# A change to a kernel

A Trainium2 kernel in raw Bass. Each change is traced through the code before it is run; then its result is given, and at the end why.

## The inputs

From the reference program:

~~~python
kernel_name = 'mk_flamingo_gated_d1_seqx_r8_6fd95e'
~~~

The reference program's inputs, by name, type and shape:

~~~text
x: float32 [32, 56, 256]
ctx_1024: float32 [32, 1500, 128]
mask_BxS2_bf1: bool [32, 1500]
g_xattn: float32 [1]
g_ffn: float32 [1]
L0_xattn_Wq: float32 [256, 2048]
L0_xattn_Wk: float32 [128, 1024]
L0_xattn_Wv: float32 [128, 1024]
L0_xattn_Wo: float32 [2048, 256]
L0_ffn_gate_w: float32 [8, 256]
L0_ffn_router_bias: float32 [8]
L0_ffn_W1: float32 [8, 256, 176]
L0_ffn_W3: float32 [8, 256, 176]
L0_ffn_W2: float32 [8, 176, 256]
L0_ffn_sw1: float32 [352, 256]
L0_ffn_sw3: float32 [352, 256]
L0_ffn_sw2: float32 [256, 352]
~~~

## The kernel

This version passes the check below. Parts that the changes do not touch are left out, as marked.

~~~python
from contextlib import ExitStack
import concourse.bass as bass
from concourse import mybir
F32, F16, BF16, U8 = mybir.dt.float32, mybir.dt.float16, mybir.dt.bfloat16, mybir.dt.uint8
ACT = mybir.ActivationFunctionType
ALU = mybir.AluOpType
AX = mybir.AxisListType
B, T, D = 32, 56, 256
S, DV = 1500, 128
H, KV, DH = 16, 8, 128
E, TOPK, INTER, NSH = 8, 2, 176, 352
NC = 12
SP = S // NC
Q = H * T
NQ = Q // 128
HALF = Q // 2
NSEG, SEG = 3, S // 3
GB = 8
G = B // GB
GT = GB * T
NT, TT = 4, GT // 4
KD = D // 128
HID = E * INTER + NSH
NH = -(-HID // 128)
# ... lines 25 to 29 left out
WS = 64.0
NS = 256.0
LOW = 32
NPB = 4
LAG = 3
SEG_SLOTS = [(), (2, 3), (0, 2), (0, 2), (0, 2), (0, 2), (0, 2, 3), (0, 2), (0, 2), (0, 2, 3), (0,), ()]
OUT_SLOTS, MAX_SLOT, ROW_SLOTS = ((4, 1), (5, 1)), (11, 0), ((11, 2), (11, 3))
KEY_STEPS = {(0, 0): ("ct", 0), (0, 2): ("mask", 0), (1, 2): ("ct", 1), (2, 2): ("mask", 1), (3, 2): ("ct", 2),
             (4, 2): ("mask", 2), (6, 2): ("c", 0)}
# ... lines 39 to 45 stand in the diff
        for slot in SEG_SLOTS[k] if has_next else ():
            plan[k][slot].append(("seg", n))
            n += 1
    assert n == (N_SEG if has_next else 0)
    if has_next:
        plan[MAX_SLOT[0]][MAX_SLOT[1]].append(("max", 0))
        for j, (k, slot) in enumerate(ROW_SLOTS):
# ... lines 53 to 57 left out
def build(nc, x, ctx, ctxT, mask, maskT, g_xattn, g_ffn, wqT, wkT, wvT, wo, gateT, rbias, w1, w3, w2, ident, pick,
          expand, before, low, out):
    with ExitStack() as stack:
# ... lines 61 to 64 left out
        def sem(name):
            return stack.enter_context(nc.semaphore(name))
        sc_ps = [ps(f"sc_ps{i}", [128, 2, 512], F32) for i in range(2)]
        o_ps = ps("o_ps", [128, 2, 512], F32)
        a_ps = ps("a_ps", [128, 2, 512], F32)
        m_hl = [sb(f"m_{p}", [128, KD, H, 128], F16) for p in ("hi", "lo")]
        n_hl = [sb(f"n_{p}", [128, H, D], F16) for p in ("hi", "lo")]
        w1_hl = [sb(f"w1_{p}", [128, KD, NH * 128], F16) for p in ("hi", "lo")]
        w3_hl = [sb(f"w3_{p}", [128, KD, NH * 128], F16) for p in ("hi", "lo")]
        w2_hl = [sb(f"w2_{p}", [128, NH, D], F16) for p in ("hi", "lo")]
        gate_sb = sb("gate_sb", [128, KD, E], F32)
        bias_sb = sb("bias_sb", [128, E], F32)
        id_sb = sb("id_sb", [128, 128], F32)
        pick_sb = sb("pick_sb", [128, NQ, 128], BF16)
        expand_sb = sb("expand_sb", [128, NH * 128], F16)
# ... lines 80 to 84 left out
        low_rows = sb("low_rows", [64, 1], F32)
        q_all = sb("q_all", [128, GB, 2, Q], F16)
        q_st = sb("q_st", [128, 2, 2, Q], F16)
# ... lines 88 to 94 left out
        mask_b = sb("mask_b", [128, S], BF16)
        mask_c = sb("mask_c", [128, 2, NC], F32)
        shift_m = sb("shift_m", [128, 128], BF16)
        shift_b = sb("shift_b", [128, 2, Q], F32)
        p_f = sb("p_f", [128, 2, Q], F32)
# ... lines 100 to 102 left out
        v_f = p_f[:, 1, :].rearrange("p (u n) -> p u n", u=2)
        maxes = sb("maxes", [128, NQ, NSEG], F32)
        neg_max = sb("neg_max", [128, NQ], F32)
        neg_pad = sb("neg_pad", [128, 128], F32)
        max_hi = sb("max_hi", [64, 128], BF16)
        den = sb("den", [128, NQ], F32)
        rden = sb("rden", [128, NQ], F32)
        o_f = sb("o_f", [128, NQ, DV], F32)
        xg = sb("xg", [128, NT, D], F32)
        xn = sb("xn", [128, NT, D], F32)
# ... lines 113 to 118 stand in the diff
        var_eps = sb("var_eps", [128, NT], F32)
        sd = sb("sd", [128, NT], F32)
        rstd = sb("rstd", [128, NT], F32)
        r_exp = sb("r_exp", [128, NT, E], F32)
        r_one = sb("r_one", [128, NT, E], F32)
        score = sb("score", [128, NT, E], F32)
        sel = sb("sel", [128, NT, E], F32)
# ... lines 126 to 130 left out
        g_pad = sb("g_pad", [128, NT, 128], F32)
        g_hi = sb("g_hi", [64, GT], F16)
        g_t = sb("g_t", [128, GT], F16)
# ... lines 134 to 161 left out
        a_used = sem("a_used")
        neg_ready = sem("neg_ready")
        o_ready = sem("o_ready")
# ... lines 165 to 170 stand in the diff
        ln_rstd = sem("ln_rstd")
        xn_ready = sem("xn_ready")
        xt_full = sem("xt_full")
        xt_hi_ready = sem("xt_hi_ready")
        xt_ready = sem("xt_ready")
        q_full = sem("q_full")
        q_hi_ready = sem("q_hi_ready")
        q_ready = sem("q_ready")
        proj_full = sem("proj_full")
        proj_copied = sem("proj_copied")
        proj_back = sem("proj_back")
        x2_ready = sem("x2_ready")
        logits_full = sem("logits_full")
        r_exp_ready = sem("r_exp_ready")
        r_step = sem("r_step")
        gate_ready = sem("gate_ready")
# ... lines 187 to 192 stand in the diff
        h_used = sem("h_used")
        y_ready = sem("y_ready")
        stored = sem("stored")
        room1 = q_all[:].rearrange("p b u q -> p (b u q)").bitcast(F32)
        room2 = keys[:].rearrange("p u n -> p (u n)").bitcast(F32)
        wq_f = room1[:, 0:H * D].rearrange("p (h n) -> p h n", h=H)
        wk_f = room1[:, H * D:H * D + KV * DV].rearrange("p (h n) -> p h n", h=KV)
        wo_f = room2[:, 0:H * D].rearrange("p (h n) -> p h n", h=H)
        wv_f = room2[:, H * D:H * D + KV * DV].rearrange("p (h n) -> p h n", h=KV)
        w1_f = room1[:, 0:KD * HID].rearrange("p (k n) -> p k n", k=KD)
# ... lines 203 to 208 stand in the diff
        def mix_out(n):
            h = n % H
            return [(m_hl[p][:, :, h, :] if n < H else n_hl[p][:, h, :]) for p in range(2)], \
                (WS / DH ** 0.5 if n < H else NS)
        def mix_ps(n):
            b = banks[n % 4][:, 0:2 * 128]
            return b.rearrange("p (k n) -> p k n", k=KD) if n < H else b
# ... lines 216 to 221 stand in the diff
            def run(g):
                half = g * (GB // 2)
                per_batch(g, 0, 0, half, True, False)
                with eng.Fori(0, (GB - 2) // 2) as r:
                    per_batch(g, r * 2 + 1, 1, half + r, False, False)
                    per_batch(g, r * 2 + 2, 0, half + r + 1, False, False)
                per_batch(g, GB - 1, 1, half + (GB // 2 - 1), False, True)
            return run
        block = stack.enter_context(nc.Block())
        @block.sync
        def _(sp):
# ... lines 233 to 236 left out
            sp.dma_start(id_sb[:, :], ident).then_inc(consts_in, 16)
            sp.dma_start(pick_sb[:, :, :], pick).then_inc(consts_in, 16)
            sp.dma_start(expand_sb[:, :], expand).then_inc(consts_in, 16)
            sp.dma_start(before_sb[:, :], before).then_inc(consts_in, 16)
            sp.dma_start(gate_sb[:, :, :], gateT.rearrange("(k p) e -> p k e", k=KD)).then_inc(consts_in, 16)
# ... lines 242 to 244 left out
            sp.dma_start(low_rows[:, :], low).then_inc(consts_in, 16)
            sp.wait_ge(mix_used, H)
            sp.dma_start(w1_f, w1.rearrange("(k p) n -> p k n", k=KD)).then_inc(w13_in, 16)
            sp.dma_start(w3_f, w3.rearrange("(k p) n -> p k n", k=KD)).then_inc(w13_in, 16)
            sp.wait_ge(mix_used, 2 * H)
            sp.dma_start(w2_f[:, 0:NH - 1, :], w2[0:(NH - 1) * 128, :].rearrange("(t p) n -> p t n", p=128)
                         ).then_inc(w2_in, 16)
            sp.dma_start(w2_f[0:HLAST, NH - 1, :], w2[(NH - 1) * 128:HID, :]).then_inc(w2_in, 16)
            def batch(g, i, u, v, first, last):
                b = g * GB + i
                sp.wait_ge(split_done, b * 2 + 1)
                sp.dma_start(ct_f[:, :], ctxT[bass.ds(b, 1)].rearrange("b d s -> (b d) s")).then_inc(ctx_in, 16)
# ... lines 257 to 262 left out
                sp.wait_ge(q_ready, g * H + H)
# ... lines 264 to 267 left out
            run = body_loop(sp, batch)
# ... lines 269 to 271 left out
        def _(pool):
            pool.sem_inc(split_done, 1)
            nc.gpsimd.memset(w1_hl[0][:, :, HID:], 0.0).then_inc(zeroed, 1)
            nc.gpsimd.memset(w1_hl[1][:, :, HID:], 0.0).then_inc(zeroed, 1)
            nc.gpsimd.memset(w3_hl[0][:, :, HID:], 0.0).then_inc(zeroed, 1)
            nc.gpsimd.memset(w3_hl[1][:, :, HID:], 0.0).then_inc(zeroed, 1)
            nc.gpsimd.memset(g_t[:, :], 0.0).then_inc(zeroed, 1)
# ... lines 279 to 284 left out
            def split_ct(b, u):
                pool.wait_ge(ct_hi_ready, b * NSEG + NSEG)
                nc.gpsimd.tensor_tensor(ct[u][1], ct_f[:, :], ct[u][0], ALU.subtract).then_inc(split_done, 1)
# ... lines 288 to 291 left out
            def batch(g, i, u, v, first, last):
                b = g * GB + i
                for k in range(NC):
                    pool.wait_ge(p_f_ready, b * NC + k + 1)
                    nc.gpsimd.tensor_tensor(p_hl[0:SP, k % NPB, 1, :], p_f[0:SP, k % 2, :], p_hl[0:SP, k % NPB, 0, :],
                                            ALU.subtract).then_inc(p_ready, 1)
# ... lines 298 to 301 left out
            run = body_loop(pool, batch)
# ... lines 303 to 307 left out
        def _(act):
            act.sem_inc(stored, 16)
            act.wait_ge(consts_in, 16 * N_CONSTS)
            nc.scalar.activation(gates_th[:, :], gates_in[:, :], ACT.Tanh).then_inc(th_ready, 1)
            for n in range(N_MIX):
                (hi, _), scale = mix_out(n)
                act.wait_ge(mix_made, n + 1)
                nc.scalar.activation(hi, mix_ps(n), ACT.Copy, scale=scale).then_inc(mix_hi, 1)
            act.wait_ge(w13_in, 32)
            nc.scalar.activation(w1_hl[0][:, :, 0:HID], w1_f, ACT.Copy, scale=WS).then_inc(w_hi, 1)
            nc.scalar.activation(w3_hl[0][:, :, 0:HID], w3_f, ACT.Copy, scale=WS).then_inc(w_hi, 1)
# ... lines 319 to 330 stand in the diff
                    act.wait_ge(ctx_in, b * 64 + 64)
                    if not first:
                        act.wait_ge(scored, b * NC - NC + 1)
                at = slice(s * SEG, (s + 1) * SEG)
                nc.scalar.activation(ct[u][0][:, at], ct_f[:, at], ACT.Copy).then_inc(ct_hi_ready, 1)
            def split_c(b, u, first):
                if not first:
                    act.wait_ge(summed, b * NC - NC)
                nc.scalar.activation(cv[u][0:SP, :, 0:DV], c_f[0:SP, :, :], ACT.Copy).then_inc(c_hi_ready, 1)
            def masks(b, u, s):
# ... lines 341 to 344 left out
                at = slice(s * SEG, (s + 1) * SEG)
                nc.scalar.activation(mask_b[:, at], mask_u8[:, at], ACT.Copy, scale=-MASKED, bias=MASKED
                                     ).then_inc(mask_ready, 1)
            def out_turn(b, j, turn, a):
                lo, hi = (0, 512) if j == 0 else (512, Q)
                act.wait_ge(a_full, turn)
                nc.scalar.activation(q_all[:, bass.ds(b[1], 1), 0, lo:hi].rearrange("p b q -> p (b q)"),
                                     a_ps[:, a, 0:hi - lo], ACT.Copy).then_inc(ot_hi, 1)
            def batch(g, i, u, v, first, last):
                b = g * GB + i
                plan = turn_plan(not last, not first)
                turn, base = [0], turns_before(g, i)
                def fill(k, slots):
                    for kind, j in sum([plan[k][slot] for slot in slots], []):
                        turn[0] += 1
                        if kind == "out":
                            out_turn((b, i - 1), j, base + turn[0], (turn[0] - 1) % 2)
                def next_keys(k, step):
                    kind, s = KEY_STEPS.get((k, step), ("", 0)) if not last else ("", 0)
                    if kind == "ct":
                        split_ct(b + 1, 1 - u, first, s)
                    elif kind == "mask":
                        masks(b + 1, 1 - u, s)
# ... lines 368 to 373 stand in the diff
                    act.wait_ge(shifted, n + 1)
                    if not (first and k < NPB):
                        act.wait_ge(summed, n - NPB + 1)
                    scores = sc_ps[k % 2][0:SP, :, 0:HALF]
# ... lines 378 to 380 left out
                    if not (first and k < 2):
                        act.wait_ge(p_ready, n - 1)
                    nc.scalar.activation(p_f[0:SP, k % 2, :].rearrange("p (a n) -> p a n", a=2), scores,
# ... lines 384 to 412 stand in the diff
                for j in range(NH):
                    act.wait_ge(h_full, g * NH + j + 1)
                    if j >= 2:
# ... lines 416 to 424 stand in the diff
            dve.sem_inc(neg_ready, 1)
            nc.vector.memset(shift_m[:, :], 0.0).then_inc(zeroed_dve, 1)
            nc.vector.memset(neg_pad[:, :], 0.0).then_inc(zeroed_dve, 1)
            nc.vector.memset(nothing[:, 4:5], 0.0)
            nc.vector.memset(g_pad[:, :, :], 0.0).then_inc(zeroed_dve, 1)
            dve.wait_ge(zeroed_dve, 3)
            nc.vector.memset(g_pad[:, :, E:E + 1], 1.0).then_inc(zeroed_dve, 1)
            dve.wait_ge(th_ready, 1)
            nc.vector.tensor_scalar(gates[:, 0:1], gates_th[:, 0:1], 1 / NS, None, ALU.mult).then_inc(gates_ready, 1)
            nc.vector.tensor_scalar(gates[:, 1:2], gates_th[:, 1:2], 1 / WS, None, ALU.mult).then_inc(gates_ready, 1)
# ... lines 435 to 439 left out
            nc.vector.memset(w2_f[HLAST:128, NH - 1, :], 0.0).then_inc(zeroed_w2, 1)
            for n, (w, f) in enumerate(((w1_hl, w1_f), (w3_hl, w3_f))):
                dve.wait_ge(w_hi, n + 1)
                nc.vector.scalar_tensor_tensor(w[1][:, :, 0:HID], f, WS, w[0][:, :, 0:HID], ALU.mult, ALU.subtract
                                               ).then_inc(w_ready, 1)
            dve.wait_ge(w_hi, 3)
            nc.vector.scalar_tensor_tensor(w2_hl[1][:, :, :], w2_f, WS, w2_hl[0][:, :, :], ALU.mult, ALU.subtract
                                           ).then_inc(w_ready, 1)
            dve.wait_ge(gates_ready, 2)
            dve.wait_ge(zeroed_dve, 4)
# ... lines 450 to 458 stand in the diff
                for t in range(NT):
                    s = nc.vector.bn_aggr(mv[0:TT, t, :], stats[0:TT, t, :])
                s.then_inc(ln_step, 1)
                dve.wait_ge(ln_step, n * 3 + 2)
                nc.vector.tensor_scalar(var_eps[0:TT, :], mv[0:TT, :, 1], EPS, None, ALU.add).then_inc(ln_step, 1)
                dve.wait_ge(ln_sd, n + 1)
# ... lines 465 to 484 stand in the diff
            def negate(b, turn):
                dve.wait_ge(a_used, turn)
                nc.vector.tensor_reduce(neg_max[:, :], maxes[:, :, :], AX.X, ALU.max, negate=True).then_inc(dve_m, 1)
                dve.wait_ge(dve_m, m_of(b) + 1)
# ... lines 489 to 503 stand in the diff
                six = o_ps[:, 0:2, 0:3 * VC].rearrange("p a (j n) -> p a j n", j=3)
                one = [o_ps[:, 0, 3 * VC:], o_ps[:, 1, 3 * VC:3 * VC + VC - CUT]]
                nc.vector.tensor_scalar(den[:, 0:6].rearrange("p (a j) -> p a j", a=2), six[:, :, :, DV], 1e-30, None,
                                        ALU.max)
                nc.vector.tensor_scalar(den[:, 6:7], one[1][:, DV - CUT:VC - CUT], 1e-30, None, ALU.max).then_inc(dve_o, 1)
                dve.wait_ge(dve_o, b * 2 + 1)
                nc.vector.reciprocal(rden[:, :], den[:, :]).then_inc(dve_o, 1)
                dve.wait_ge(dve_o, b * 2 + 2)
                for a in range(2):
                    nc.vector.tensor_tensor(o_f[:, 3 * a:3 * a + 3, :], six[:, a, :, 0:DV],
                                            rden[:, 3 * a:3 * a + 3].unsqueeze(2).broadcast_to([128, 3, DV]), ALU.mult)
                nc.vector.tensor_scalar(o_f[:, 6, 0:CUT], one[0], rden[:, 6:7], None, ALU.mult)
                nc.vector.tensor_scalar(o_f[:, 6, CUT:DV], one[1][:, 0:DV - CUT], rden[:, 6:7], None, ALU.mult
                                        ).then_inc(o_ready, 1)
            def out_turn(b, i, j, a):
                lo, hi = (0, 512) if j == 0 else (512, Q)
                dve.wait_ge(ot_hi, b * N_O + j + 1)
                nc.vector.tensor_tensor(q_all[:, bass.ds(i, 1), 1, lo:hi].rearrange("p b q -> p (b q)"),
                                        a_ps[:, a, 0:hi - lo],
                                        q_all[:, bass.ds(i, 1), 0, lo:hi].rearrange("p b q -> p (b q)"),
                                        ALU.subtract).then_inc(a_used, 1)
            def add_shift(b, k, u, turns):
                dve.wait_ge(scored, b * NC + k + 2)
                if k == 0:
                    dve.wait_ge(a_used, turns)
                halves = sc_ps[k % 2][0:SP, :, 0:HALF]
# ... lines 530 to 545 stand in the diff
                b = g * GB + i
                plan = turn_plan(not last, not first)
                turn, base = 0, turns_before(g, i)
                for k in range(NC):
                    for slot in range(4):
                        if slot == 1:
                            if k == LAG - 1 and not first:
                                normalise(b - 1)
# ... lines 554 to 586 stand in the diff
                    dve.wait_ge(r_step, r0 + n)
                flat = "p t e -> p (t e)"
                dve.wait_ge(r_exp_ready, g + 1)
# ... lines 590 to 611 left out
                for at in (0, LOW):
                    s = nc.vector.tensor_tensor(g_pad[0:TT, :, at:at + E], w_top[0:TT, :, :],
                                                w_rec[0:TT, :].unsqueeze(2).broadcast_to([TT, NT, E]), ALU.mult)
                s.then_inc(gate_ready, 1)
                dve.wait_ge(g_full, g + 1)
                nc.vector.tensor_copy(g_hi[:, :], a_ps[0:64, 0, 0:GT]).then_inc(g_ready, 1)
# ... lines 618 to 643 stand in the diff
                mm = None
                for n, (a, c) in enumerate(((0, 0), (0, 1), (1, 0))):
                    mm = nc.tensor.matmul(outs, lhs[a], rhs[c], start=first and n == 0, stop=last and n == 2, **kw)
                return mm
            pe.sem_inc(scored, 1)
            pe.wait_ge(wq_in, 32)
            for n in range(N_MIX):
# ... lines 651 to 655 left out
                if n < H:
                    for k in range(KD):
                        mm = nc.tensor.matmul(mix_ps(n)[:, k, :], wq_f[:, h, k * 128:(k + 1) * 128],
                                              wk_f[:, h // 2, :], start=True, stop=True)
                else:
                    mm = nc.tensor.matmul(mix_ps(n), wv_f[:, h // 2, :], wo_f[:, h, :], start=True, stop=True)
                mm.then_inc(mix_made, 1)
# ... lines 663 to 702 stand in the diff
                if not (first and k < 2):
                    pe.wait_ge(p_f_ready, n - 1)
                if k == 0:
                    pe.wait_ge(split_done, b * 2 + 2)
                keys_k = slice(k * SP, (k + 1) * SP)
                for n_pass, (kp, qp) in enumerate(((0, 0), (0, 1), (1, 0))):
                    for a in range(2):
                        mm = nc.tensor.matmul(sc_ps[k % 2][0:SP, a, 0:HALF], ct[u][kp][:, keys_k],
# ... lines 711 to 713 left out
                mm.then_inc(scored, 1)
            def weighted(b, k, u, first, slot2):
                pe.wait_ge(p_ready, b * NC + k + 1)
                if k == 0:
                    pe.wait_ge(split_done, b * 2 + 3)
                    if not first:
                        pe.wait_ge(o_ready, b)
                hi, lo = p_hl[0:SP, k % NPB, 0, :], p_hl[0:SP, k % NPB, 1, :]
                for t in range(NQ):
                    q = slice(t * 128, (t + 1) * 128)
                    pieces = [(t // 3, (t % 3) * VC, 0, VC)] if t < 6 else [(0, 3 * VC, 0, CUT), (1, 3 * VC, CUT, VC)]
                    for n, (p, c, w) in enumerate(((hi, 0, VC), (hi, VC, DV), (lo, 0, VC))):
                        for bank, at, c0, c1 in pieces:
                            c1 = min(c1, w)
                            mm = nc.tensor.matmul(o_ps[:, bank, at:at + c1 - c0], p[:, q],
                                                  cv[u][0:SP, k, c + c0:c + c1],
                                                  start=k == 0 and t in (0, 3) and n == 0,
                                                  stop=k == NC - 1 and n == 2, skip_group_check=True)
                    if t == 3:
                        slot2()
                mm.then_inc(summed, 1)
            def batch(g, i, u, v, first, last):
                b = g * GB + i
                plan = turn_plan(not last, not first)
                base = turns_before(g, i)
# ... lines 739 to 743 left out
                for k in range(NC):
# ... lines 745 to 748 left out
                    if k >= LAG:
                        weighted(b, k - LAG, u, first, lambda: fill(k, 2))
                    elif k < LAG - 1 and not first:
                        weighted(b - 1, NC - LAG + k, 1 - u, False, lambda: fill(k, 2))
                    else:
# ... lines 754 to 802 stand in the diff
                        acc = a_ps[0:TT, t // 2, (t % 2) * D:(t % 2 + 1) * D]
                        hid = [h_hl[:, j % 2, p, t * TT:(t + 1) * TT] for p in range(2)]
# ... lines 805 to 824 stand in the diff
    import concourse.bacc as bacc
    from concourse import mybir as mb
    from concourse.bass_utils import run_bass_kernel_spmd as launch
# ... lines 828 to 840 left out
    before = np.zeros((128, E * E), np.float32)
# ... lines 842 to 871 left out
~~~

## The check

Each version is built for the chip and then run in the instruction-level simulator with its race detector on. The run must end, and the outputs must be finite and agree with the reference within bounds. A version can fail by a data race, a semaphore race, a deadlock, NaN or inf, wrong values, a read of memory that it has not written, or a refusal by the build. The simulator fills memory that was never written with NaN and refuses most reads of bytes that still belong to an earlier tile.

## Change 1, to the kernel above

~~~diff
--- before.py
+++ after.py
@@ -39,7 +39,9 @@
 POOL_CT, POOL_C = 4, 7
 N_SEG = NQ * NSEG
 N_M, N_O = N_SEG + 1 + len(ROW_SLOTS), len(OUT_SLOTS)
-PROLOGUE = [("seg", j) for j in range(N_SEG)] + [("max", 0), ("row", 0), ("row", 1)]
+FIRST = [("seg", j) for j in range(N_SEG)] + [("max", 0), ("row", 0), ("row", 1)]
+TURNS_AROUND = [(0, 1)] + [(1, 1)] * 11 + [(1, 0)] + [(0, 0)] * (-(-(E * INTER + NSH) // 128) - 13)
+assert sum(a + b for a, b in TURNS_AROUND) == N_M
 def turn_plan(has_next, has_last):
     plan, n = [[[] for _ in range(4)] for _ in range(NC)], 0
     for k in range(NC):
@@ -113,6 +115,7 @@
         max_junk = [xn[:, 2 * a:2 * a + 2, :].rearrange("p t d -> p (t d)")[:, 0:SEG] for a in range(2)]
         xt_f = o_f[:, :, :].rearrange("p j d -> p (j d)").rearrange("p (k n) -> p k n", k=KD)
         xt_hl = [sb(f"xt_{p}", [128, KD, GT], F16) for p in ("hi", "lo")]
+        x_next = p_f[:, :, :].rearrange("p u n -> p (u n)")[:, 0:NT * D].rearrange("p (t n) -> p t n", t=NT)
         proj_t = xt_f
         stats = sb("stats", [128, NT, 6], F32)
         mv = sb("mv", [128, NT, 2], F32)
@@ -165,6 +168,7 @@
         ot_hi = sem("ot_hi")
         dve_m = sem("dve_m")
         dve_o = sem("dve_o")
+        x_next_in = sem("x_next_in")
         x_in = sem("x_in")
         ln_step = sem("ln_step")
         ln_sd = sem("ln_sd")
@@ -187,6 +191,7 @@
         g_full = sem("g_full")
         g_ready = sem("g_ready")
         h_full = sem("h_full")
+        e_full = sem("e_full")
         silu_ready = sem("silu_ready")
         h_step = sem("h_step")
         h_ready = sem("h_ready")
@@ -203,6 +208,8 @@
         w3_f = room1[:, KD * HID:2 * KD * HID].rearrange("p (k n) -> p k n", k=KD)
         w2_f = room2[:, 0:NH * D].rearrange("p (t n) -> p t n", t=NH)
         banks = [sc_ps[0][:, 0, :], sc_ps[0][:, 1, :], sc_ps[1][:, 0, :], sc_ps[1][:, 1, :]]
+        a_banks = [a_ps[:, 0, :], a_ps[:, 1, :]]
+        ffn_bank = [o_ps[:, 1, :]]
         N_CONSTS = 9
         N_ZERO = 6
         N_MIX = 2 * H
@@ -216,6 +223,12 @@
         def turns_before(g, i):
             return g * ((N_M + N_O) * GB) + (i * (N_M + N_O) + (N_M if isinstance(i, int) and i == 0 else N_M - N_O))
         STEPS_M = 2
+        def ln_of(g, has_next):
+            return g * 2 + 1, g * 2 + (2 if has_next else 1)
+        def all_groups(eng, group):
+            with eng.Fori(0, G - 1) as g:
+                group(g, True)
+            group(G - 1, False)
         def m_of(b):
             return b * STEPS_M
         def body_loop(eng, per_batch):
@@ -319,12 +332,14 @@
             act.wait_ge(w2_in, 32)
             act.wait_ge(zeroed_w2, 1)
             nc.scalar.activation(w2_hl[0][:, :, :], w2_f, ACT.Copy, scale=WS).then_inc(w_hi, 1)
-            def layer_norm(n):
+            def root(n):
                 act.wait_ge(ln_step, n * 3 + 3)
                 nc.scalar.activation(sd[0:TT, :], var_eps[0:TT, :], ACT.Sqrt).then_inc(ln_sd, 1)
+            def split_x(n, keep_f):
                 for k in range(KD):
                     act.wait_ge(xt_full, n * KD + k + 1)
-                    nc.scalar.activation(xt_f[:, k, :], o_ps[:, k, 0:GT], ACT.Copy)
+                    if keep_f:
+                        nc.scalar.activation(xt_f[:, k, :], o_ps[:, k, 0:GT], ACT.Copy)
                     nc.scalar.activation(xt_hl[0][:, k, :], o_ps[:, k, 0:GT], ACT.Copy).then_inc(xt_hi_ready, 1)
             def split_ct(b, u, first, s):
                 if s == 0:
@@ -368,6 +383,10 @@
                     elif kind == "c":
                         split_c(b + 1, 1 - u, first)
                 for k in range(NC):
+                    if first and k == 3:
+                        act.wait_ge(stored, g * 16 + 16)
+                        act.dma_start(xg[0:TT, :, :], x[bass.ds(g * GT, GT), :].rearrange("(t p) n -> p t n", p=TT)
+                                      ).then_inc(x_in, 16)
                     n = b * NC + k
                     fill(k, (0, 1))
                     next_keys(k, 0)
@@ -384,29 +403,39 @@
                                          ACT.Exp).then_inc(p_f_ready, 1)
                     fill(k, (2, 3))
                     next_keys(k, 2)
-            run = body_loop(act, batch)
-            with act.Fori(0, G) as g:
-                act.wait_ge(stored, g * 16 + 16)
-                act.dma_start(xg[0:TT, :, :], x[bass.ds(g * GT, GT), :].rearrange("(t p) n -> p t n", p=TT)
-                              ).then_inc(x_in, 16)
-                layer_norm(g * 2)
+            def load_next(g):
+                act.dma_start(x_next[0:TT, :, :], x[bass.ds(g * GT, GT), :].rearrange("(t p) n -> p t n", p=TT)
+                              ).then_inc(x_next_in, 16)
+            def queries(g):
                 for h in range(H):
                     act.wait_ge(q_full, g * H + h + 1)
                     nc.scalar.activation(q_all[:, :, 0, h * T:(h + 1) * T],
                                          banks[h % 4][:, 0:GT].rearrange("p (b t) -> p b t", b=GB), ACT.Copy,
                                          scale=1 / WS).then_inc(q_hi_ready, 1)
-                b0 = g * GB
+            def first_keys(b0):
                 for s in range(NSEG):
                     split_ct(b0, 0, True, s)
                     masks(b0, 0, s)
                 split_c(b0, 0, True)
+            run = body_loop(act, batch)
+            def group(g, has_next):
                 run(g)
+                b_last, ln_next, ln_own = g * GB + GB - 1, *ln_of(g, has_next)
                 for j in range(N_O):
-                    out_turn((b0 + GB - 1, GB - 1), j, g * ((N_M + N_O) * GB) + (N_M + N_O) * GB - N_O + j + 1, j)
+                    out_turn((b_last, GB - 1), j, (g + 1) * ((N_M + N_O) * GB) - N_O + j + 1, j)
+                if has_next:
+                    load_next(g + 1)
+                    root(ln_next)
+                    first_keys(g * GB + GB)
                 for k in range(KD):
                     act.wait_ge(proj_full, g * KD + k + 1)
                     nc.scalar.activation(proj_t[:, k, :], banks[k][:, 0:GT], ACT.Copy).then_inc(proj_copied, 1)
-                layer_norm(g * 2 + 1)
+                    if k == 0 and has_next:
+                        split_x(ln_next, False)
+                root(ln_own)
+                if has_next:
+                    queries(g + 1)
+                split_x(ln_own, True)
                 act.wait_ge(logits_full, g + 1)
                 nc.scalar.activation(r_exp[0:TT, :, :].rearrange("p t e -> p (t e)"), a_ps[0:TT, 0, 0:NT * E], ACT.Exp,
                                      scale=-1.0).then_inc(r_exp_ready, 1)
@@ -416,9 +445,15 @@
                         act.wait_ge(h_step, (g * NH + j - 2) * 3 + 1)
                     nc.scalar.activation(s_f[:, j % 2, :], sc_ps[j % 2][:, 0, 0:GT], ACT.Silu, scale=1 / WS
                                          ).then_inc(silu_ready, 1)
-                act.wait_ge(y_ready, (g + 1) * NT)
+                act.wait_ge(y_ready, g * NT + NT)
                 act.dma_start(out[bass.ds(g * GT, GT), :].rearrange("(t p) n -> p t n", p=TT), xg[0:TT, :, :]
                               ).then_inc(stored, 16)
+            load_next(0)
+            root(0)
+            split_x(0, False)
+            queries(0)
+            first_keys(0)
+            all_groups(act, group)
             act.wait_ge(stored, (G + 1) * 16)
         @block.vector
         def _(dve):
@@ -450,9 +485,9 @@
             dve.wait_ge(consts_in, 16 * N_CONSTS)
             def carry_wait(column):
                 nc.vector.tensor_copy(nothing[:, column:column + 1], nothing[:, 4:5])
-            def layer_norm(n):
+            def layer_norm(n, src):
                 for t in range(NT):
-                    s = nc.vector.bn_stats(stats[0:TT, t, :], xg[0:TT, t, :])
+                    s = nc.vector.bn_stats(stats[0:TT, t, :], src[0:TT, t, :])
                 s.then_inc(ln_step, 1)
                 dve.wait_ge(ln_step, n * 3 + 1)
                 carry_wait(3)
@@ -465,20 +500,28 @@
                 nc.vector.reciprocal(rstd[0:TT, :], sd[0:TT, :]).then_inc(ln_rstd, 1)
                 dve.wait_ge(ln_rstd, n + 1)
                 for t in range(NT):
-                    nc.vector.tensor_scalar(xn[0:TT, t, :], xg[0:TT, t, :], mv[0:TT, t, 0:1], rstd[0:TT, t:t + 1],
+                    nc.vector.tensor_scalar(xn[0:TT, t, :], src[0:TT, t, :], mv[0:TT, t, 0:1], rstd[0:TT, t:t + 1],
                                             ALU.subtract, ALU.mult).then_inc(xn_ready, 1)
+            def split_x(n):
                 for k in range(KD):
                     dve.wait_ge(xt_hi_ready, n * KD + k + 1)
                     nc.vector.tensor_tensor(xt_hl[1][:, k, :], o_ps[:, k, 0:GT], xt_hl[0][:, k, :], ALU.subtract
                                             ).then_inc(xt_ready, 1)
-            def seg(b, n, turn, a):
+            def queries(g):
+                for h in range(H):
+                    dve.wait_ge(q_hi_ready, g * H + h + 1)
+                    at = slice(h * T, (h + 1) * T)
+                    nc.vector.scalar_tensor_tensor(q_all[:, :, 1, at],
+                                                   banks[h % 4][:, 0:GT].rearrange("p (b t) -> p b t", b=GB), 1 / WS,
+                                                   q_all[:, :, 0, at], ALU.mult, ALU.subtract).then_inc(q_ready, 1)
+            def seg(b, n, turn, bank, a):
                 s, j = n // NQ, n % NQ
                 if j == 0:
                     dve.wait_ge(mask_ready, b * NSEG + s + 1)
                     carry_wait(2)
                 dve.wait_ge(a_full, turn)
                 carry_wait(a)
-                nc.vector.tensor_tensor_reduce(max_junk[a], a_ps[:, a, 0:SEG], mask_b[:, s * SEG:(s + 1) * SEG],
+                nc.vector.tensor_tensor_reduce(max_junk[a], bank[:, 0:SEG], mask_b[:, s * SEG:(s + 1) * SEG],
                                                1.0, -3e38, ALU.add, ALU.max, maxes[:, j, s:s + 1]
                                                ).then_inc(a_used, 1)
                 return j, s
@@ -489,15 +532,15 @@
                 for at in (0, LOW):
                     s = nc.vector.tensor_scalar(neg_pad[:, at:at + NQ], neg_max[:, :], 1e28, None, ALU.min)
                 s.then_inc(neg_ready, 1)
-            def row(b, u, j, turn, a):
+            def row(b, u, j, turn, bank):
                 lo, hi = (0, 512) if j == 0 else (512, Q)
                 dve.wait_ge(a_full, turn)
-                nc.vector.tensor_copy(shift_b[:, u, lo:hi], a_ps[:, a, 0:hi - lo]).then_inc(a_used, 1)
-            def shift(b, turn, a):
+                nc.vector.tensor_copy(shift_b[:, u, lo:hi], bank[:, 0:hi - lo]).then_inc(a_used, 1)
+            def shift(b, turn, bank):
                 dve.wait_ge(a_full, turn)
-                nc.vector.tensor_copy(max_hi[:, :], a_ps[0:64, a, 0:128]).then_inc(dve_m, 1)
+                nc.vector.tensor_copy(max_hi[:, :], bank[0:64, 0:128]).then_inc(dve_m, 1)
                 dve.wait_ge(dve_m, m_of(b) + 2)
-                nc.vector.scalar_tensor_tensor(shift_m[0:64, :], max_hi[:, :], low_rows[:, 0:1], a_ps[0:64, a, 0:128],
+                nc.vector.scalar_tensor_tensor(shift_m[0:64, :], max_hi[:, :], low_rows[:, 0:1], bank[0:64, 0:128],
                                                ALU.mult, ALU.add).then_inc(a_used, 1)
             def normalise(b):
                 dve.wait_ge(summed, b * NC + NC)
@@ -530,16 +573,16 @@
                 nc.vector.scalar_tensor_tensor(halves, halves, mask_c[0:SP, u, k:k + 1],
                                                shift_b[0:SP, u, :].rearrange("p (a n) -> p a n", a=2),
                                                ALU.add, ALU.add).then_inc(shifted, 1)
-            def take(kind, j, g, i, u, base, n):
-                b, turn, a = g * GB + i, base + n, (n - 1) % 2
+            def take(kind, j, g, i, u, base, n, places):
+                b, turn, a, bank = g * GB + i, base + n, (n - 1) % 2, places[(n - 1) % len(places)]
                 if kind == "seg":
-                    seg(b + 1, j, turn, a)
+                    seg(b + 1, j, turn, bank, a)
                     if j == N_SEG - 1:
                         negate(b + 1, turn)
                 elif kind == "max":
-                    shift(b + 1, turn, a)
+                    shift(b + 1, turn, bank)
                 elif kind == "row":
-                    row(b + 1, 1 - u, j, turn, a)
+                    row(b + 1, 1 - u, j, turn, bank)
                 elif kind == "out":
                     out_turn(b - 1, i - 1, j, a)
             def batch(g, i, u, v, first, last):
@@ -554,33 +597,29 @@
                             add_shift(b, k, u, base)
                         for kind, j in plan[k][slot]:
                             turn += 1
-                            take(kind, j, g, i, u, base, turn)
+                            take(kind, j, g, i, u, base, turn, a_banks)
             run = body_loop(dve, batch)
-            with dve.Fori(0, G) as g:
+            def group(g, has_next):
+                run(g)
+                b_last, ln_next, ln_own = g * GB + GB - 1, *ln_of(g, has_next)
+                normalise(b_last)
+                for j in range(N_O):
+                    out_turn(b_last, GB - 1, j, j)
+                if has_next:
+                    dve.wait_ge(x_next_in, g * 16 + 32)
+                    layer_norm(ln_next, x_next)
+                    split_x(ln_next)
                 dve.wait_ge(x_in, g * 16 + 16)
-                layer_norm(g * 2)
-                for h in range(H):
-                    dve.wait_ge(q_hi_ready, g * H + h + 1)
-                    at = slice(h * T, (h + 1) * T)
-                    nc.vector.scalar_tensor_tensor(q_all[:, :, 1, at],
-                                                   banks[h % 4][:, 0:GT].rearrange("p (b t) -> p b t", b=GB), 1 / WS,
-                                                   q_all[:, :, 0, at], ALU.mult, ALU.subtract).then_inc(q_ready, 1)
-                b0 = g * GB
-                turn0 = g * ((N_M + N_O) * GB)
-                for n, (kind, j) in enumerate(PROLOGUE):
-                    take(kind, j, g, -1, 1, turn0, n + 1)
-                run(g)
-                normalise(b0 + GB - 1)
-                for j in range(N_O):
-                    out_turn(b0 + GB - 1, GB - 1, j, j)
+                dve.wait_ge(proj_back, g * KD + KD)
                 for t in range(NT):
-                    if t == 0:
-                        dve.wait_ge(proj_back, g * KD + KD)
                     nc.vector.scalar_tensor_tensor(xg[0:TT, t, :], banks[2 + t // 2][0:TT, (t % 2) * D:(t % 2 + 1) * D],
                                                    gates[0:TT, 0:1],
                                                    xg[0:TT, t, :], ALU.mult, ALU.add).then_inc(x2_ready, 1)
                 dve.wait_ge(x2_ready, g * NT + NT)
-                layer_norm(g * 2 + 1)
+                layer_norm(ln_own, xg)
+                if has_next:
+                    queries(g + 1)
+                split_x(ln_own)
                 r0 = g * 11
                 def step(ins, n):
                     ins.then_inc(r_step, 1)
@@ -618,26 +657,41 @@
                 dve.wait_ge(g_ready, g * 2 + 1)
                 nc.vector.scalar_tensor_tensor(g_t[0:64, :], g_hi[:, :], low_rows[:, 0:1], a_ps[0:64, 0, 0:GT],
                                                ALU.mult, ALU.add).then_inc(g_ready, 1)
+                next_turn0, taken = (g + 1) * ((N_M + N_O) * GB), [0]
+                def turns(number):
+                    for kind, j in FIRST[taken[0]:taken[0] + number] if has_next else ():
+                        taken[0] += 1
+                        take(kind, j, g + 1, -1, 1, next_turn0, taken[0], ffn_bank)
                 for j in range(NH):
                     n = g * NH + j
+                    turns(TURNS_AROUND[j][0])
                     dve.wait_ge(silu_ready, n + 1)
                     if j >= 2:
                         dve.wait_ge(h_used, n - 1)
                     nc.vector.tensor_tensor(v_f[:, 0, :], sc_ps[j % 2][:, 1, 0:GT], s_f[:, j % 2, :], ALU.mult
                                             ).then_inc(h_step, 1)
                     dve.wait_ge(h_step, n * 3 + 1)
-                    nc.vector.scalar_tensor_tensor(v_f[:, 1, :], v_f[:, 0, :], 1 / WS, o_ps[:, j % 2, 0:GT],
+                    dve.wait_ge(e_full, n + 1)
+                    nc.vector.scalar_tensor_tensor(v_f[:, 1, :], v_f[:, 0, :], 1 / WS, o_ps[:, 0, 0:GT],
                                                    ALU.mult, ALU.mult).then_inc(h_step, 1)
                     dve.wait_ge(h_step, n * 3 + 2)
                     nc.vector.tensor_copy(h_hl[:, j % 2, 0, 0:GT], v_f[:, 1, :]).then_inc(h_step, 1)
                     dve.wait_ge(h_step, n * 3 + 3)
                     nc.vector.tensor_tensor(h_hl[:, j % 2, 1, 0:GT], v_f[:, 1, :], h_hl[:, j % 2, 0, 0:GT],
                                             ALU.subtract).then_inc(h_ready, 1)
+                    turns(TURNS_AROUND[j][1])
                 dve.wait_ge(h_used, g * NH + NH)
                 for t in range(NT):
                     acc = a_ps[0:TT, t // 2, (t % 2) * D:(t % 2 + 1) * D]
                     nc.vector.scalar_tensor_tensor(xg[0:TT, t, :], acc, gates[0:TT, 1:2], xg[0:TT, t, :],
                                                    ALU.mult, ALU.add).then_inc(y_ready, 1)
+            dve.wait_ge(x_next_in, 16)
+            layer_norm(0, x_next)
+            split_x(0)
+            queries(0)
+            for n, (kind, j) in enumerate(FIRST):
+                take(kind, j, 0, -1, 1, 0, n + 1, a_banks)
+            all_groups(dve, group)
         @block.tensor
         def _(pe):
             def product(outs, lhs, rhs, first=True, last=True, **kw):
@@ -663,40 +717,49 @@
             pe.wait_ge(w_ready, 3)
             pe.wait_ge(zeroed, N_ZERO)
             pe.wait_ge(consts_in, 16 * N_CONSTS)
-            def layer_norm(n):
+            def transpose_x(n):
                 pe.wait_ge(xn_ready, n * NT + NT)
                 for k in range(KD):
                     for t in range(NT):
                         mm = nc.tensor.transpose(o_ps[:, k, t * TT:(t + 1) * TT], xn[0:TT, t, k * 128:(k + 1) * 128],
                                                  id_sb[0:TT, 0:TT])
                     mm.then_inc(xt_full, 1)
-                pe.wait_ge(xt_ready, n * KD + KD)
-            def take(kind, j, g, i, u, v, base, n, banks_free=False):
-                b, a = g * GB + i, (n - 1) % 2
+            def queries(g, before_bank_2):
+                for h in range(H):
+                    if h == 2:
+                        before_bank_2()
+                    if h >= 4:
+                        pe.wait_ge(q_ready, g * H + h - 3)
+                    for k in range(KD):
+                        mm = product(banks[h % 4][:, 0:GT], [m[:, k, h, :] for m in m_hl],
+                                     [xt[:, k, :] for xt in xt_hl], k == 0, k == KD - 1)
+                    mm.then_inc(q_full, 1)
+            def take(kind, j, g, i, u, v, base, n, places=a_banks, start=False):
+                b, bank = g * GB + i, places[(n - 1) % len(places)]
                 if kind == "row" and j == 0:
                     pe.wait_ge(a_used, base + (n - 1))
-                elif not banks_free:
-                    pe.wait_ge(a_used, base + (n - 2))
+                elif not start or n > len(places):
+                    pe.wait_ge(a_used, base + (n - len(places)))
                 if kind == "seg":
                     s, t = j // NQ, j % NQ
                     if t == 0:
                         pe.wait_ge(ct_hi_ready, (b + 1) * NSEG + s + 1)
                     if j == 0:
                         pe.wait_ge(staged[1 - u], (v + u + 1) * 16)
-                    mm = nc.tensor.matmul(a_ps[:, a, 0:SEG], q_st[:, 1 - u, 0, t * 128:(t + 1) * 128],
+                    mm = nc.tensor.matmul(bank[:, 0:SEG], q_st[:, 1 - u, 0, t * 128:(t + 1) * 128],
                                           ct[1 - u][0][:, s * SEG:(s + 1) * SEG], start=True, stop=True)
                 elif kind == "row":
                     for t in (range(0, 4) if j == 0 else range(4, NQ)):
-                        mm = nc.tensor.matmul(a_ps[:, a, (t % 4) * 128:(t % 4 + 1) * 128], pick_sb[:, t, :],
+                        mm = nc.tensor.matmul(bank[:, (t % 4) * 128:(t % 4 + 1) * 128], pick_sb[:, t, :],
                                               shift_m[:, :], start=True, stop=True)
                 elif kind == "max":
                     pe.wait_ge(neg_ready, b + 3)
-                    mm = nc.tensor.transpose(a_ps[:, a, 0:128], neg_pad[:, :], id_sb[:, :])
+                    mm = nc.tensor.transpose(bank[:, 0:128], neg_pad[:, :], id_sb[:, :])
                 else:
                     if j == 0:
                         pe.wait_ge(o_ready, b)
                     for t in (range(0, 4) if j == 0 else range(4, NQ)):
-                        mm = nc.tensor.transpose(a_ps[:, a, (t % 4) * 128:(t % 4 + 1) * 128], o_f[:, t, :], id_sb[:, :])
+                        mm = nc.tensor.transpose(bank[:, (t % 4) * 128:(t % 4 + 1) * 128], o_f[:, t, :], id_sb[:, :])
                 mm.then_inc(a_full, 1)
             def scores(b, k, u, v, first, slot0):
                 n = b * NC + k
@@ -754,49 +817,50 @@
                         fill(k, 2)
                     fill(k, 3)
             run = body_loop(pe, batch)
-            with pe.Fori(0, G) as g:
-                layer_norm(g * 2)
-                for h in range(H):
-                    if h >= 4:
-                        pe.wait_ge(q_ready, g * H + h - 3)
-                    for k in range(KD):
-                        mm = product(banks[h % 4][:, 0:GT], [m[:, k, h, :] for m in m_hl],
-                                     [xt[:, k, :] for xt in xt_hl], k == 0, k == KD - 1)
-                    mm.then_inc(q_full, 1)
-                b0 = g * GB
-                turn0 = g * ((N_M + N_O) * GB)
-                pe.wait_ge(q_ready, g * H + H)
-                for n, (kind, j) in enumerate(PROLOGUE):
-                    take(kind, j, g, -1, 1, g * (GB // 2) - 1, turn0, n + 1, banks_free=n < 2)
+            def group(g, has_next):
                 run(g)
+                b_last, ln_next, ln_own = g * GB + GB - 1, *ln_of(g, has_next)
+                next_turn0 = (g + 1) * ((N_M + N_O) * GB)
                 for k in range(NC - LAG, NC):
-                    weighted(b0 + GB - 1, k, 1, False, lambda: None)
+                    weighted(b_last, k, 1, False, lambda: None)
                 for j in range(N_O):
-                    take("out", j, g, GB, 0, 0, turn0 + (N_M + N_O) * GB - N_O, j + 1)
-                pe.wait_ge(a_used, turn0 + (N_M + N_O) * GB)
+                    take("out", j, g, GB, 0, 0, next_turn0 - N_O, j + 1)
+                pe.wait_ge(a_used, next_turn0)
                 for k in range(KD):
                     for h in range(H):
                         ot = [q_all[:, :, p, h * T:(h + 1) * T] for p in range(2)]
                         mm = product(banks[k][:, 0:GT], [n_[:, h, k * 128:(k + 1) * 128] for n_ in n_hl], ot,
                                      h == 0, h == H - 1)
                     mm.then_inc(proj_full, 1)
+                    if k == 0 and has_next:
+                        transpose_x(ln_next)
                 for k in range(KD):
                     pe.wait_ge(proj_copied, g * KD + k + 1)
                     for t in range(NT):
                         mm = nc.tensor.transpose(banks[2 + t // 2][0:TT, (t % 2) * D + k * 128:(t % 2) * D + (k + 1) * 128],
                                                  proj_t[:, k, t * TT:(t + 1) * TT], id_sb[:, :])
                     mm.then_inc(proj_back, 1)
-                layer_norm(g * 2 + 1)
+                if has_next:
+                    pe.wait_ge(xt_ready, ln_next * KD + KD)
+                    queries(g + 1, lambda: pe.wait_ge(x2_ready, g * NT + NT))
+                transpose_x(ln_own)
+                pe.wait_ge(xt_ready, ln_own * KD + KD)
                 for t in range(NT):
                     for k in range(KD):
                         mm = nc.tensor.matmul(a_ps[0:TT, 0, t * E:(t + 1) * E], xt_f[:, k, t * TT:(t + 1) * TT],
                                               gate_sb[:, k, :], start=k == 0, stop=k == KD - 1)
                 mm.then_inc(logits_full, 1)
-                pe.wait_ge(gate_ready, g + 1)
-                for t in range(NT):
-                    mm = nc.tensor.transpose(a_ps[:, 0, t * TT:(t + 1) * TT], g_pad[0:TT, t, :], id_sb[0:TT, 0:TT])
-                mm.then_inc(g_full, 1)
-                pe.wait_ge(g_ready, g * 2 + 2)
+                if has_next:
+                    pe.wait_ge(q_ready, (g + 1) * H + H)
+                else:
+                    pe.wait_ge(x2_ready, g * NT + NT)
+                def hidden(j):
+                    hid = slice(j * 128, (j + 1) * 128)
+                    for a, w in enumerate((w1_hl, w3_hl)):
+                        for k in range(KD):
+                            mm = product(sc_ps[j % 2][:, a, 0:GT], [p[:, k, hid] for p in w],
+                                         [xt[:, k, :] for xt in xt_hl], k == 0, k == KD - 1)
+                    mm.then_inc(h_full, 1)
                 def down(j):
                     pe.wait_ge(h_ready, g * NH + j + 1)
                     for t in range(NT):
@@ -805,20 +869,41 @@
                         mm = product(acc, hid, [w[:, j, :] for w in w2_hl], j == 0 and t % 2 == 0, j == NH - 1,
                                      skip_group_check=True)
                     mm.then_inc(h_used, 1)
+                taken = [0]
+                def turns(number):
+                    for kind, j in FIRST[taken[0]:taken[0] + number] if has_next else ():
+                        taken[0] += 1
+                        take(kind, j, g + 1, -1, 1, (g + 1) * (GB // 2) - 1, next_turn0, taken[0], ffn_bank, start=True)
+                hidden(0)
+                hidden(1)
+                pe.wait_ge(gate_ready, g + 1)
+                for t in range(NT):
+                    mm = nc.tensor.transpose(a_ps[:, 0, t * TT:(t + 1) * TT], g_pad[0:TT, t, :], id_sb[0:TT, 0:TT])
+                mm.then_inc(g_full, 1)
+                pe.wait_ge(g_ready, g * 2 + 2)
                 for j in range(NH):
                     if j >= 2:
                         pe.wait_ge(h_ready, g * NH + j - 1)
-                    hid = slice(j * 128, (j + 1) * 128)
-                    for a, w in enumerate((w1_hl, w3_hl)):
-                        for k in range(KD):
-                            product(sc_ps[j % 2][:, a, 0:GT], [p[:, k, hid] for p in w], [xt[:, k, :] for xt in xt_hl],
-                                    k == 0, k == KD - 1)
-                    nc.tensor.matmul(o_ps[:, j % 2, 0:GT], expand_sb[:, hid], g_t[:, :], start=True, stop=True
-                                     ).then_inc(h_full, 1)
+                        hidden(j)
+                    turns(TURNS_AROUND[j][0])
+                    if j >= 1:
+                        pe.wait_ge(h_step, (g * NH + j - 1) * 3 + 2)
+                    nc.tensor.matmul(o_ps[:, 0, 0:GT], expand_sb[:, j * 128:(j + 1) * 128], g_t[:, :],
+                                     start=True, stop=True).then_inc(e_full, 1)
                     if j >= 1:
                         down(j - 1)
+                    turns(TURNS_AROUND[j][1])
                 down(NH - 1)
-                pe.wait_ge(y_ready, g * NT + NT)
+                if has_next:
+                    pe.wait_ge(a_used, next_turn0 + N_M)
+                    pe.wait_ge(y_ready, g * NT + NT)
+            transpose_x(0)
+            pe.wait_ge(xt_ready, KD)
+            queries(0, lambda: None)
+            for n, (kind, j) in enumerate(FIRST):
+                take(kind, j, 0, -1, 1, -1, 0, n + 1, start=True)
+            pe.wait_ge(q_ready, H)
+            all_groups(pe, group)
 def kernel(x, ctx_1024, mask_BxS2_bf1, g_xattn, g_ffn, L0_xattn_Wq, L0_xattn_Wk, L0_xattn_Wv, L0_xattn_Wo,
            L0_ffn_gate_w, L0_ffn_router_bias, L0_ffn_W1, L0_ffn_W3, L0_ffn_W2, L0_ffn_sw1, L0_ffn_sw3, L0_ffn_sw2):
     import numpy as np
~~~

### Trace

1. Hunks in order.
- `PROLOGUE` becomes `FIRST`; `TURNS_AROUND` spreads its turns over the FFN.
- `x_next` is a view of `p_f`, columns 0 to 1023.
- Semaphores `x_next_in` and `e_full`; lists `a_banks`, `ffn_bank` (`o_ps` bank 1).
- `ln_of` and `all_groups`: the last group is peeled.
- ACT: `layer_norm` splits into `root` and `split_x`; the `xg` load moves to `k == 3`; next group's load, keys and queries move into the group.
- DVE: same split, bank arguments, turns inside the hidden loop.
- PE: `transpose_x`, `queries`, `hidden`, a separate expand matmul, and turns in `o_ps` bank 1.

2. Constants. NQ=7, N_SEG=21, N_M=24, N_O=2, HID=1760, NH=14. `TURNS_AROUND` has 1+11+1+1=14 entries and sums to 1+22+1=24. The assertion holds, and `TURNS_AROUND[j]` exists for j=0..13.

3. Layer-norm numbers. Prologue uses 0. g=0 uses 1, 2; g=1 uses 3, 4; g=2 uses 5, 6; g=3, the last, uses 7. All three engines run next before own. `ln_step` waits of n*3+k and `xt_full` waits of n*KD+k+1 therefore climb without a gap. `x_next_in` is 16 after `load_next(0)` and g*16+32 after group g's load, as DVE waits.

4. Does the DMA into `x_next` meet live `p_f` data? Pool reads `p_f` in batch 7. ACT issues `load_next` after both `out_turn` calls, whose `a_full` follows PE's `o_ready` wait, which follows all of `summed`, which follows `p_ready`. Pool is done. Later `v_f` writes overlap columns 896 to 1023, but DVE has already read `x_next`; PE's `xn_ready` wait and the `xt_hi_ready` return stand between. The alias of `s_f` is left out. Even if it sits in `p_f`, ACT has seen `xt_full` for `ln_next` before the first Silu. This closes.

5. `xg` load at `k == 3`: `act.wait_ge(stored, g * 16 + 16)` covers the previous store. The printed junk view is of `xn`, not `xg`. DVE waits `x_in` g*16+16 before x2. Final `stored` is (G+1)*16 = 80: 16 initial plus four stores. Good.

6. `xn` and `o_f`. DVE writes `xn` for `ln_next`, then for `ln_own`. PE's reads for `ln_next` end before `xt_full`, which ACT passes through `xt_hi_ready` to DVE's `split_x(ln_next)`. `xt_f` and `proj_t` are both `o_f`; could `split_x(ln_next)` destroy `proj_t[:,0]`? `keep_f` is False there, so no write is made. `split_x(ln_own, True)` waits `xt_full`, issued after PE's transposes of `proj_t` and after the queries that read `xt_hl`. TensorE matmuls complete in program order, by the Trainium skill's TensorE page, so those reads are over.

7. Group tail as a wait graph, g=0. PE: proj k=0, `transpose_x(1)`, proj k=1, back transposes after `proj_copied`, `xt_ready` 4, queries. ACT: load, `root(1)`, first keys of b=8, copy k=0, `split_x(1)`, copy k=1, `root(2)`, queries, `split_x(2)`. DVE: normalise, out turns, layer norm 1, split 1, x2, layer norm 2, queries, split 2. `root(2)` needs x2, which needs PE's back transposes, which need only ACT's copies. PE queries 0 and 1 use banks 0 and 1; `before_bank_2` waits `x2_ready` 4, which DVE reaches without a query. h=4 waits `q_ready` 17, after layer norm 2, whose square root ACT gives before its queries. No cycle.

8. First keys of b=8 now come before proj. They need `ctx_in` 576. SP loads b=8 after `split_done` 17, before its `q_ready` wait, so the load does not hang on the queries. `ct[0]`, `cv[0]` and `mask_c[:,0]` were last used by batch 6, and ACT has already passed batch 7's out turns. `mask_b` was last read by batch 7's segs during batch 6. Pool's group-level lines and some SP staging lines are left out; nothing is concluded from them.

9. `q_all` overwrite: both proj passes read it. ACT's `queries(g + 1)` follows `proj_full` for k=1, and DVE's half follows `q_hi_ready`. Staging then follows `q_ready`, and PE's first seg waits `staged[0]` at (v+2)*16 with v=3, that is 80, the fifth use of that slot. It matches.

10. PSUM in the FFN. `hidden(0)` and `hidden(1)` write all of `sc_ps`; PE first waits `q_ready` (g+1)*H+H, or `x2_ready` in the last group, where banks 0 and 1 were closed by `proj_copied`. Logits and gate transposes use `a_ps` bank 0: `gate_ready` follows `r_exp`, and `g_ready` comes before `down(0)`. Expand uses `o_ps` bank 0, freed first by `xt_ready` and later by `h_step` (n-1)*3+2, which is the `v_f[:, 1, :]` multiply that reads that bank. Turns use bank 1. So DVE reading one bank while PE writes the other is not the same bank, and `start` on one does not clear bits of the other.

11. Hidden loop by hand, local counts.
- j=0: PE expands, then issues turn 1 with no `a_used` wait; `xt_ready` had freed bank 1. DVE makes h 0, then takes turn 1.
- j=1: PE waits `a_used` +1, issues turn 2; expand waits `h_step` 2; `down(0)`; turn 3 waits `a_used` +2, given by DVE before its h 1.
- j=2: `h_ready` 1 frees `sc_ps[0]`; turn 4 waits +3, which DVE gives after h 1, whose `e_full` 2 exists. DVE's `h_used` 1 came from `down(0)`.
- j=10 second: turn 21, last seg; DVE negates. j=11 first: turn 22, max, waits `neg_ready` b+3 with b=7, i.e. 10: one initial plus batches 0 to 8. Turn 23 waits +22.
- j=12: turn 24 waits +23. j=13: none.
Both sides keep one order and no trip waits on its own future.

12. `max_junk[a]` and the carry columns still alternate by `a=(n-1)%2`. With one bank PE waits `a_used` n-1 before turn n, stronger than the former n-2, so the write two turns back is finished when `a_full` n arrives.

13. Into the next group: PE waits `a_used` next_turn0+24 and `y_ready` before `a_ps`, `o_ps` and `sc_ps` are reused. Batch 0's base is g*208+24, agreeing with `add_shift`. `shift_b[:,0]` is written by turns 23 and 24 with `1 - u` = 0 and read by batch 0 with u=0. The last group does not need this wait.

14. In the prologue, `a_banks` with `start=True` skips waits for n=1, 2 only; n=3 waits `a_used` 1. Row slices last reach 1344+448=1792, inside x. The new APs keep existing kinds of operands; SBUF does not grow.

15. No fault was found on the printed lines. The riskiest new access is the next group's turns in `o_ps` bank 1 beside the expand matmul in bank 0. It is closed by `pe.wait_ge(a_used, base + (n - len(places)))` and the `h_step` wait. What remains is the left-out Pool and SP ordering, now met earlier. The forecast is a pass.

Verdict before the run: it passes the check (chance of passing: 84 in 100).

### Result

The version passed the check.

## Why change 1 passed

A near version failed with a data race:

~~~text
RaceCondition: Single-core race (core 0)
READ(p_f) without proper synchronization with prior op WRITE(p_f) which is DVE instruction #918, but this READ is only synchronized with DVE instructions through #914.
Prior Instruction I-3216 : DVE TensorTensor wait:S[silu_ready]>=R[DVE_tmp_3213] out=[dt.float32@p_f_set+896:[[1792, 128], [1, 448]]] in=[dt.float32@sc_ps1_set+512:[[1024, 128], [1, 448]], dt.float32@p_f_set+448:[[1792, 128], [1, 448]]] op=AluOpType.mult  update:S[h_step]++1
[cut]
~~~

From that version to this one:

~~~diff
--- before.py
+++ after.py
@@ -611,5 +611,4 @@
                     split_x(ln_next)
                 dve.wait_ge(x_in, g * 16 + 16)
-                carry_wait(3)
                 dve.wait_ge(proj_back, g * KD + KD)
                 for t in range(NT):
@@ -672,7 +671,5 @@
                     nc.vector.tensor_tensor(v_f[:, 0, :], sc_ps[j % 2][:, 1, 0:GT], s_f[:, j % 2, :], ALU.mult
                                             ).then_inc(h_step, 1)
-                    if j == 0:
-                        dve.wait_ge(h_step, n * 3 + 1)
-                        carry_wait(2)
+                    dve.wait_ge(h_step, n * 3 + 1)
                     dve.wait_ge(e_full, n + 1)
                     nc.vector.scalar_tensor_tensor(v_f[:, 1, :], v_f[:, 0, :], 1 / WS, o_ps[:, 0, 0:GT],
~~~

The easiest place to break is the hidden loop on the Vector engine. `v_f[:, 0, :]` is written by one multiply and read by the next, which this change edits: it adds `dve.wait_ge(e_full, n + 1)` and reads `o_ps[:, 0, 0:GT]`. The unconditional `dve.wait_ge(h_step, n * 3 + 1)` stays between them. It asks for 1 at n=0, 4 at n=1 and 40 at n=13, each met only once that trip's write has completed. `e_full` counts PE's expand matmuls and says nothing about the DVE write.

The near version ran this wait only under `if j == 0`. Its message names a write at `p_f_set+896`, which is `v_f[:, 0, :]`, with inputs from `sc_ps1_set` and `p_f_set+448`. So j is odd, a trip without the wait. The message does not print the reader; it is likely the following multiply. That read was ordered only through #914, the write being #918.

The message supplies this pair's lack of ordering. The Trainium skill's VectorE page gives the ground: the DRAIN after every DVE op is no visibility fence and does not make a same-engine read after write safe; in this kernel the semaphore wait between the two multiplies orders them. The near version's extra `carry_wait(3)` and `carry_wait(2)`, which this version does not have, are not what this message reports; their separate effect is not run.

The trace in hindsight. The forecast was right. Steps 7 and 11 closed the cycles and step 10 the banks. Step 11 gives trip order and quotes neither the `v_f[:, 0, :]` pair nor `dve.wait_ge(h_step, n * 3 + 1)`, so the risk shown by the near version was never tested. Step 15 ranks the `o_ps` bank 1 turns as riskiest; no run tests that. Step 4 rested partly on the unseen place of `s_f`; the message puts its odd half at `p_f_set+448`, inside `x_next`, and step 4's `xt_full` argument covers it. Steps 8 and 15 left Pool and SP ordering open; for the simulator the pass settles it, for a chip it is not run.

To carry over. When a wait on another engine is added between a Vector write and the Vector read of the same bytes, check that a wait that covers the write, such as one on the write's own semaphore, or an explicit drain still stands between them on every trip, not only the first.
